# A change to a kernel

A Trainium2 kernel in raw Bass. Each change is traced through the code before it is run; then its result is given, and at the end why.

## The inputs

From the reference program:

~~~python
kernel_name = 'mk_lm_tower_d1_tok_ids1024_r4_0f86dd'
~~~

The reference program's inputs, by name, type and shape:

~~~text
x: int32 [2, 2048]
L0_tok_weight: float32 [256, 50257]
L0_tok_bias: float32 [256]
L0_attn_norm_g: float32 [256]
L0_attn_norm_b: float32 [256]
L0_attn_Wq: float32 [256, 1024]
L0_attn_Wkv: float32 [256, 2048]
L0_attn_q_scale: float32 [64]
L0_attn_k_scale: float32 [64]
L0_attn_null_kv: float32 [16, 4, 64]
L0_attn_Wout: float32 [1024, 256]
L0_ffn_gate_w: float32 [8, 256]
L0_ffn_lb_bias: float32 [8]
L0_ffn_w1: float32 [8, 256, 256]
L0_ffn_w2: float32 [8, 256, 256]
L0_ffn_cfc: float32 [256, 256]
L0_ffn_cproj: float32 [256, 256]
~~~

## The kernel

This version passes the check below. Parts that the changes do not touch are left out, as marked.

~~~python
import concourse.bass as bass
from concourse import mybir
from contextlib import ExitStack
def lm_tower_kernel(nc, x, table, tok_bias, norm_g, norm_b, Wq, Wkv, q_scale, k_scale, null_kv, Wout,
                    gate_w, lb_bias, w1, w2, cfc, cproj, out):
    fp32, fp16, bf16 = mybir.dt.float32, mybir.dt.float16, mybir.dt.bfloat16
    i32, u32 = mybir.dt.int32, mybir.dt.uint32
    ALU = mybir.AluOpType
    ACT = mybir.ActivationFunctionType
    AX = mybir.AxisListType
    NB, N = x.shape
    V, D = table.shape
    DH = q_scale.shape[0]
    H = Wq.shape[1] // DH
    NN = null_kv.shape[1] // 2
    E, HF = w1.shape[0], w1.shape[2]
    C = D // 128
    FC = HF // 128
    T = N // 128
    G = 4
    GW = G * 128
    NG = T // G
    NP = H // 2
    NK = N + NN
    TK = T + 1
    PG = T // 2 + 1
    EA = E + 1
    PAIRS = NB * NP
    start = 2.0 ** -0.5
    SLOPE = [start * start ** i for i in range(H)]
    QK_SCALE = 8.0
    LN_EPS = 1e-5
    NEG = -1e30
    ROWS = (64, 0)
    SPAN = (slice(0, 65), slice(0, 128))
    blocks = []
    for ig in range(NG):
        for jt in range(G * ig + G + 1):
            rows = 128 if jt < G * ig + G else NN
            blocks.append((ig, jt, rows, max(128 * (jt - G * ig) - NN, 0)))
# ... lines 41 to 46 stand in the diff
        widths = [512] * a + ([256, 258] if it % G == G - 1 else [128 * (it % G) + 128 + NN])
        k0 = 0
        for c, w in enumerate(widths):
            units.append((it, c, k0, w, c == len(widths) - 1))
            k0 += w
    UNITS = len(units)
# ... lines 53 to 67 stand in the diff
    def embed(b, t0, step):
# ... lines 69 to 81 stand in the diff
        for s in range(TK):
            s0 = t0 + step * s
            at(s0, "proj", t, s)
# ... lines 85 to 101 stand in the diff
            at(s0, "scores_a", t, n)
            at(s0 + 0.6, "max", t, n)
            if n in last_unit:
                ig = last_unit.index(n)
                at(s0 + 0.9, "shift", t, ig)
                at(s0 + 1.7, "turn_shift", t, ig)
                at(s0 + 2.3, "keep_shift", t, ig)
                at(s0 + 2.4, "put_shift", t, ig)
# ... lines 110 to 138 stand in the diff
                at(s + 3.5 + 0.8 * (u % 2), "store_y", b, u)
                at(s + 5.4 + 0.8 * (u % 2), "logits", b, u)
# ... lines 141 to 158 left out
    at(-46, "null_sum")
    at(-45, "null_root")
# ... lines 161 to 177 stand in the diff
            at(PAIR * (b * NP - 4) + BLKS + 3 + 2.4 * u, "gather", b, u)
        embed(b, PAIR * (b * NP - 2) + 50, 3.8)
    for b in range(NB - 1):
        gate(b, PAIR * (PAIRS - 1) + 2, 4.5)
    TAIL = PAIR * PAIRS + 14
    at(PAIR * (PAIRS - 1) + 1, "load_experts")
    gate(NB - 1, TAIL + 1, 4.5)
# ... lines 185 to 189 left out
    for _, _, kind, which in plan:
        if kind in SHARED:
# ... lines 192 to 195 left out
    with ctx:
        def sb(name, shape, dt=fp32):
            return ctx.enter_context(nc.sbuf_tensor(name, shape, dt))
        def sem(name):
            return ctx.enter_context(nc.semaphore(name))
        ident = sb("ident", [128, 128])
        ident16 = sb("ident16", [128, 128], fp16)
        mask_a = sb("mask_a", [128, 128 + NN], bf16)
        pos = sb("pos", [128, WR], fp16)
        tab_l = sb("tab_l", [128, 2, 512], bf16)
        tab_r = sb("tab_r", [128, 2, WR], bf16)
        key0 = sb("key0", [128, T, SLOTS])
        tab_k = sb("tab_k", [128, 2, T, SLOTS])
# ... lines 209 to 214 stand in the diff
        iota8 = sb("iota8", [128, E])
        bias_bc = sb("bias_bc", [128, D])
        g_col = sb("g_col", [128, C])
        b_col = sb("b_col", [128, C])
        scl = sb("scl", [128, DH])
# ... lines 220 to 225 left out
        xT = sb("xT", [128, C, NK])
        xnT = sb("xnT", [128, C, N])
        xs = sb("xs", [128, 4, D])
        xn = sb("xn", [128, 2, D])
        stats = sb("stats", [128, 4, 6])
        mv = sb("mv", [128, 3, NB, T, 2])
# ... lines 232 to 241 stand in the diff
        rnorm = sb("rnorm", [128, 2, 4])
        tqk = sb("tqk", [128, 2, 512])
        blk = sb("blk", [128, 2, 1152], fp16)
        STK, LOW, VT = 2 * NK, 2 * NK, TK * 2 * DH
        arena = [sb(f"arena{i}", [128, STK + LOW + VT]) for i in range(2)]
        stk = [a[:, 0:STK].bitcast(fp16).rearrange("p (z a n) -> p z a n", z=2, a=2) for a in arena]
        low = [a[:, STK:STK + LOW].bitcast(fp16).rearrange("p (z a n) -> p z a n", z=2, a=2) for a in arena]
        vt = [a[:, STK + LOW:].rearrange("p (t z d) -> p t z d", z=2, d=DH) for a in arena]
# ... lines 250 to 255 left out
        mk = sb("mk", [128, 2, G, SLOTS])
        rowmax = sb("rowmax", [128, 2, G])
# ... lines 258 to 269 stand in the diff
        GATE = EA * (C * HF + FC * D)
        lg, lgb, top, topi_, topf, oh0, oh1, sig = [
# ... lines 272 to 276 left out
        def bank(b):
            return ps[:, b, :]
        def bank16(b):
            return ps[:, b, :].bitcast(fp16)
        A0, S0, O0, M0 = 0, 2, 4, 6
        c_par = sem("c_par")
        e_par = sem("e_par")
        c_pool = sem("c_pool")
# ... lines 285 to 299 stand in the diff
        xt_out = sem("xt_out")
        wqkv_in = [sem(f"wqkv_in{i}") for i in range(2)]
        wo_in = [sem(f"wo_in{i}") for i in range(2)]
        nv_in = [sem(f"nv_in{i}") for i in range(2)]
        proj_done = sem("proj_done")
        sq_ready = sem("sq_ready")
        v_read = sem("v_read")
        p_read = sem("p_read")
# ... lines 308 to 320 stand in the diff
        ta_done = sem("ta_done")
        nk_in = sem("nk_in")
        low_in = [sem(f"low_in{i}") for i in range(PG)]
        tab_ready = sem("tab_ready")
        a_ready = sem("a_ready")
        a_read = sem("a_read")
        max_ready = sem("max_ready")
        aug_ready = sem("aug_ready")
        aug_tr = sem("aug_tr")
        aug_kept = sem("aug_kept")
# ... lines 331 to 333 left out
        exp_done = sem("exp_done")
# ... lines 335 to 341 stand in the diff
        yt_out = sem("yt_out")
# ... lines 343 to 348 left out
        h2_ready = sem("h2_ready")
# ... lines 350 to 356 stand in the diff
            if n > 0:
                eng.wait_ge(s, n)
        def shared_of(kind, *which):
            return bank(M0 + shared[(kind, which)][0] % 2)
# ... lines 361 to 364 left out
        def _(sp):
# ... lines 366 to 380 left out
            wo_v = Wout.rearrange("(n p) d -> n p d", p=128)
            def load_proj(t):
                p, r = t % NP, t % 2
                need(sp, proj_done, TK * (t - 1))
                sp.dma_start(wqkv[:, r, :, 0:128], wq_v[:, :, p, :]).then_inc(wqkv_in[r], 16)
                sp.dma_start(wqkv[:, r, :, 128:256], wkv_v[:, :, 0, p, :]).then_inc(wqkv_in[r], 16)
# ... lines 387 to 401 stand in the diff
                sp.dma_start(vt[r][0:NN, 0, :, :], nv[:, p, :, 1, :]).then_inc(nv_in[r], 16)
            def copy_low(t, g):
                r = t % 2
                sp.wait_ge(ta_done, PG * t + g + 1)
                if g == 0:
                    sp.wait_ge(nk_in, t + 1)
# ... lines 408 to 433 left out
            for _, _, kind, which in plan:
# ... lines 435 to 438 left out
                elif kind == "null_v":
                    null_v(*which)
                elif kind == "copy_low":
# ... lines 442 to 449 stand in the diff
                    store(*which)
            sp.wait_ge(stored, 16 * NB * NG)
        @block.gpsimd
        def _(pool):
            n = [0]
            def made(ins):
                n[0] += 1
                ins.then_inc(c_pool, 1)
                pool.wait_ge(c_pool, n[0])
            made(pool.memset(ident[:, :], 0.0))
# ... lines 460 to 466 stand in the diff
                pool.indirect_dma_start(h[:, b, u, :], None, table[:, :],
                                        bass.IndirectOffsetOnAxis(ap=idx[:, b, u:u + 1], axis=0),
                                        bounds_check=V - 1, oob_is_err=False).then_inc(gathered[b * T // 2 + u // 2], 16)
            def constants():
                made(pool.memset(mask_a[:, :], 0.0))
# ... lines 472 to 477 stand in the diff
                                        pattern=[[1, 128]], channel_multiplier=-1))
                ok = dict(allow_small_or_imprecise_dtypes=True)
                made(pool.iota(key_pos[:, :], pattern=[[128, TK]], base=-128 * (T - G), channel_multiplier=1, **ok))
# ... lines 481 to 493 left out
                pool.tensor_tensor(null_sq[:, :], null_k[:, :], null_k[:, :], ALU.mult).then_inc(null_sq_ready, 1)
            def null_root():
                pool.wait_ge(null_n_ready, 1)
                pool.tensor_scalar(null_n[:, :], null_n[:, :], 1e-24, None, ALU.max).then_inc(null_r_ready, 1)
                pool.wait_ge(null_r_ready, 1)
                pool.tensor_tensor(null_n[:, :], null_n[:, :], minus_half[0:H * NN, 0:1], ALU.pow).then_inc(null_r_ready, 1)
            def root(k, b, e):
# ... lines 501 to 507 stand in the diff
                n = TK * t + s
                rows, c0 = (128, 0) if s < T else (NN, 2)
                pool.wait_ge(ssq_ready, n + 1)
                pool.tensor_scalar(nsq[0:rows, s % 2, c0:4], ssq[0:rows, s % 2, c0:4], 1e-24, None, ALU.max).then_inc(nsq_ready, 1)
# ... lines 512 to 550 stand in the diff
                if kind == "constants":
# ... lines 552 to 558 left out
                elif kind in ("root1", "root2", "root3"):
# ... lines 560 to 569 stand in the diff
                act.wait_ge(null_turned, 1)
                nc.scalar.activation(null_ka[:, :], shared16_of("null_turn")[:, 0:H * NN], ACT.Copy).then_inc(null_ready, 1)
            def store_x(b, u):
                src = shared_of("turn_x", b, u)
                act.wait_ge(xt_ready, T * b + u + 1)
                act.wait_ge(c_par, 16 * NPAR)
                nc.scalar.activation(xT[:, :, NN + 128 * u:NN + 128 * u + 128], src[:, 0:C * 128].rearrange("p (c n) -> p c n", c=C), ACT.Copy)
                for c in range(C):
                    last = nc.scalar.activation(xnT[:, c, 128 * u:128 * u + 128], src[:, (C + c) * 128:(C + c + 1) * 128], ACT.Identity,
                                                bias=b_col[:, c:c + 1], scale=g_col[:, c:c + 1])
                last.then_inc(xt_out, 1)
            def square(t, s):
                n = TK * t + s
                rows, c0 = (128, 0) if s < T else (NN, 128)
                p = shared_of("proj", t, s)
                act.wait_ge(proj_done, n + 1)
                need(act, ssq_ready, n - 1)
# ... lines 587 to 596 stand in the diff
                                         tqk[:, g % 2, :].rearrange("p (z e d) -> p z e d", z=2, d=DH), ACT.Copy).then_inc(hi_ready, 1)
                else:
                    nc.scalar.activation(blk[0:NN, g % 2, 512:768].rearrange("p (e z d) -> p e z d", z=2, d=DH)[:, :, 1, :],
                                         tqk[0:NN, g % 2, 256:384].rearrange("p (e d) -> p e d", d=DH), ACT.Copy).then_inc(hi_ready, 1)
            def keep(t, g):
                r = t % 2
                src = shared16_of("turn", t, g)
# ... lines 604 to 608 left out
                else:
                    nc.scalar.activation(stk[r][:, 1, :, N:NK], src[:, 512:1024].rearrange("p (a n) -> p a n", a=2)[:, :, 0:NN],
                                         ACT.Copy).then_inc(ta_done, 1)
                if g == 0:
                    p = t % NP
                    act.wait_ge(ta_done, PG * t + 1)
# ... lines 615 to 623 stand in the diff
                if n >= PB:
                    on_dve, count = summed[n - PB]
# ... lines 626 to 644 stand in the diff
                                     shared_of("turn_y", b, u)[:, 0:C * 128].rearrange("p (c n) -> p c n", c=C),
                                     ACT.Copy).then_inc(yt_out, 1)
            def sigmoid(b):
                act.wait_ge(lg_ready, T * (b + 1))
                nc.scalar.activation(sig[:, :, :], lg[:, :, :], ACT.Exp, scale=-1.0).then_inc(ex_ready, 1)
# ... lines 650 to 655 left out
            for _, _, kind, which in plan:
# ... lines 657 to 660 left out
                elif kind == "high":
# ... lines 662 to 671 stand in the diff
                    store_y(*which)
# ... lines 673 to 679 left out
        def _(dve):
# ... lines 681 to 685 left out
            def link(ins):
                dve.wait_ge(chain, step(ins))
# ... lines 688 to 731 left out
            def ssq_(t, s):
                n = TK * t + s
                rows, c0 = (128, 0) if s < T else (NN, 2)
                dve.wait_ge(sq_ready, n + 1)
                need(dve, nsq_ready, n - 1)
                nc.vector.tensor_reduce(ssq[0:rows, s % 2, c0:4], sq[0:rows, s % 2, 64 * c0:256].rearrange("p (a d) -> p a d", d=DH),
# ... lines 738 to 752 stand in the diff
                    nc.vector.tensor_tensor(
                        blk[:, g % 2, DH:960].rearrange("p (z e d) -> p z e d", z=2, d=DH)[:, :, 0:7:2, :],
                        tqk[:, g % 2, :].rearrange("p (z e d) -> p z e d", z=2, d=DH),
                        blk[:, g % 2, :].rearrange("p (z e d) -> p z e d", z=2, d=DH)[:, :, 0:7:2, :],
                        ALU.subtract).then_inc(blk_ready, 1)
                else:
                    b2 = blk[0:NN, g % 2, 512:768].rearrange("p (e z d) -> p e z d", z=2, d=DH)
                    nc.vector.tensor_tensor(b2[:, :, 0, :], tqk[0:NN, g % 2, 256:384].rearrange("p (e d) -> p e d", d=DH),
                                            b2[:, :, 1, :], ALU.subtract).then_inc(blk_ready, 1)
# ... lines 762 to 769 stand in the diff
                    nc.vector.tensor_tensor_reduce(bank(A0 + hd)[:, 0:w], bank(A0 + hd)[:, 0:w], tab, 1.0, NEG, ALU.add, ALU.max,
                                                   mx[:, hd, it, c:c + 1]).then_inc(a_read, 1)
            def shift(t, ig):
                k = NG * t + ig
                its = slice(G * ig, G * ig + G)
                dve.wait_ge(a_read, 2 * (UNITS * t + last_unit[ig] + 1))
# ... lines 776 to 780 left out
                nc.vector.tensor_tensor(aug[:, k % 2, :, :], tab_g[:, :, its], rowmax[:, :, :], ALU.subtract).then_inc(aug_ready, 1)
            def keep_shift(t, ig):
# ... lines 783 to 785 left out
                    dve.wait_ge(aug_in[(k - 2) % NG], 32 * ((k - 2) // NG + 1))
# ... lines 787 to 822 stand in the diff
                dve.wait_ge(xt_ready, NB * T)
                need(dve, yt_ready, b * T + 2 * e - 2)
                for u in (2 * e, 2 * e + 1):
                    nc.vector.tensor_scalar(xs[:, u % 4, :], h[:, b, u, :], mv[:, 2, b, u, 0:1], rstd[:, 2, b, u:u + 1],
                                            ALU.subtract, ALU.mult).then_inc(y_ready, 1)
# ... lines 828 to 860 left out
            def add_y(b, m, k):
# ... lines 862 to 865 left out
                for s in range(2):
                    u = G * ig + 2 * k + s
                    last = nc.vector.scalar_tensor_tensor(out=h[:, b, u, :], in0=bank(A0 + n % 2)[:, s * D:s * D + D],
                                                          scalar=wmoe[:, b, u, e:e + 1], in1=h[:, b, u, :], op0=ALU.mult, op1=ALU.add)
                last.then_inc(h2_added, 1)
            for _, _, kind, which in plan:
# ... lines 872 to 877 left out
                elif kind == "add_o":
# ... lines 879 to 886 stand in the diff
                    unit(*which)
                elif kind == "low":
# ... lines 889 to 912 left out
        def _(pe):
            mm = nc.tensor.matmul
            tr = nc.tensor.transpose
            def shared_bank(kind, *which):
                k = shared[(kind, which)][0]
                if k >= 2:
                    before, count = shared_users[k - 2]
                    pe.wait_ge(RELEASE[before], count)
                return M0 + k % 2
# ... lines 922 to 963 left out
            def scores_a(t, n):
                it, c, k0, w, diag = units[n]
# ... lines 966 to 969 left out
                for i in range(2):
                    half = slice(DH * i, DH * i + DH)
                    mm(bank(A0 + i)[:, 0:w], l[half, 0, i, 128 * it:128 * it + 128], l[half, 1, i, k0:k0 + w],
                       start=True, stop=True).then_inc(a_ready, 1)
            def turn_shift(t, ig):
                k = NG * t + ig
                pe.wait_ge(aug_ready, k + 1)
# ... lines 977 to 983 stand in the diff
                    pe.wait_ge(aug_in[ig], 32 * (t + 1))
                    pe.wait_ge(ta_done, PG * t + min(2 * ig + 3, PG))
                    pe.wait_ge(nk_in, t + 1)
                    for g in range(min(2 * ig + 3, PG)):
                        pe.wait_ge(low_in[g], (64 if g < PG - 1 else 32) * (t + 1))
# ... lines 989 to 997 left out
                last = mm(dst[0:rows, 0:w], l[SPAN[hd], 1, hd, j], l[SPAN[hd], 0, hd, q], start=False, stop=not diag)
                if diag:
                    mw = min(128 - m0, w)
# ... lines 1001 to 1030 stand in the diff
                for c in range(C):
                    last = tr(bank(k)[:, c * 128:c * 128 + 128], xs[:, u % 4, c * 128:c * 128 + 128], ident[:, :])
                last.then_inc(yt_ready, 1)
            def logits(b, u):
                pe.wait_ge(yt_out, T * b + u + 1)
                k = shared_bank("logits", b, u)
                for c in range(C):
                    last = mm(bank(k)[:, 0:E], yT[b][:, c, 128 * u:128 * u + 128], gw[:, c, :], start=(c == 0), stop=(c == C - 1))
                last.then_inc(gate_ready, 1)
            def first(b, m):
                n = EA * NG * b + m
                e, ig = divmod(m, NG)
# ... lines 1043 to 1049 stand in the diff
                for f in range(FC):
                    for c in range(C):
                        last = mm(bank(S0 + 2 * (n % 2) + f), w1s[:, e, c, f * 128:f * 128 + 128], yT[b][:, c, ig * GW:ig * GW + GW],
                                  start=(c == 0), stop=(c == C - 1))
                last.then_inc(h1_ready, 1)
# ... lines 1055 to 1119 left out
~~~

## The check

Each version is built for the chip and then run in the instruction-level simulator with its race detector on. The run must end, and the outputs must be finite and agree with the reference within bounds. A version can fail by a data race, a semaphore race, a deadlock, NaN or inf, wrong values, a read of memory that it has not written, or a refusal by the build. The simulator fills memory that was never written with NaN and refuses most reads of bytes that still belong to an earlier tile.

## Change 1, to the kernel above

~~~diff
--- before.py
+++ after.py
@@ -41,6 +41,8 @@
     BLKS = len(blocks)
     PAIR = 2 * BLKS
     last_block = [max(m for m in range(BLKS) if blocks[m][0] == ig) for ig in range(NG)]
+    def block_of(m):
+        return (m % 2, *blocks[m // 2])
     units = []
     for it in range(T):
         a = it // G
@@ -53,15 +55,20 @@
     SLOTS = NG + 1
     last_unit = [max(n for n in range(UNITS) if units[n][0] // G == ig) for ig in range(NG)]
     WR = 512 + NN
-    def side(m):
-        return m % 2 if blocks[m % BLKS][0] else 0
     PB = 6
-    DVE_SUMS = ()
+    AB = 3
+    DVE_SUMS = ((NG - 1, 1),)
     summed, so_far = [], [0, 0]
     for n in range(PAIRS * PAIR):
-        on_dve = blocks[n % BLKS][0] in DVE_SUMS
-        so_far[on_dve] += 1
+        hd, ig, jt, _, _ = block_of(n % PAIR)
+        on_dve = (ig, hd) in DVE_SUMS
+        adds = jt > 0 or ig == 0
+        so_far[on_dve] += adds
         summed.append((on_dve, so_far[on_dve]))
+    for n in range(PAIRS * PAIR):
+        hd, ig, jt, _, _ = block_of(n % PAIR)
+        if jt == 0 and ig > 0:
+            summed[n] = summed[n + 2]
     plan = []
     def at(time, kind, *which):
         plan.append((round(time, 4), len(plan), kind, which))
@@ -69,13 +76,13 @@
         for e in range(T // 2):
             s = t0 + step * e
             at(s, "embed", b, e)
-            at(s + 1.0, "root1", b, e)
-            at(s + 2.0, "norm1", b, e)
-            at(s + 3.4, "root2", b, e)
-            at(s + 4.4, "norm2", b, e)
+            at(s + 0.6, "root1", b, e)
+            at(s + 1.8, "norm1", b, e)
+            at(s + 2.4, "root2", b, e)
+            at(s + 3.6, "norm2", b, e)
             for u in (2 * e, 2 * e + 1):
-                at(s + 5.4 + 0.8 * (u % 2), "turn_x", b, u)
-                at(s + 5.9 + 0.8 * (u % 2), "store_x", b, u)
+                at(s + 4.6 + 0.8 * (u % 2), "turn_x", b, u)
+                at(s + 5.1 + 0.8 * (u % 2), "store_x", b, u)
     def project(t, t0, step):
         at(t0 - 60, "load_proj", t)
         at(t0 + 40, "load_out", t)
@@ -85,17 +92,16 @@
             at(s0 + 0.5, "square", t, s)
             at(s0 + 1.2, "ssq", t, s)
             at(s0 + 1.3, "inv_norm", t, s)
-            at(s0 + 2.9, "unit", t, s)
-            at(s0 + 3.0, "scale_k", t, s)
+            at(s0 + 2.6, "unit", t, s)
             if s == 0:
-                at(s0 + 3.1, "null_v", t)
+                at(s0 + 2.7, "null_v", t)
             if s % 2 == 1 or s == T:
                 g = s // 2
-                at(s0 + 4.2, "high", t, g)
-                at(s0 + 5.0, "low", t, g)
-                at(s0 + 6.0, "turn", t, g)
-                at(s0 + 6.5, "keep", t, g)
-                at(s0 + 6.6, "copy_low", t, g)
+                at(s0 + 3.5, "high", t, g)
+                at(s0 + 4.3, "low", t, g)
+                at(s0 + 5.3, "turn", t, g)
+                at(s0 + 5.8, "keep", t, g)
+                at(s0 + 5.9, "copy_low", t, g)
     def maxima(t, t0, step):
         for n in range(UNITS):
             s0 = t0 + step * n
@@ -110,29 +116,24 @@
     wout_from = [-1000.0]
     def attend(t, t0):
         for m in range(PAIR):
-            s0 = t0 + m - 0.9 * (m % 2)
-            at(s0, "scores", t, m)
-            at(s0 + 0.5, "exp", t, m)
-            at(s0 + 1.4, "sum_p", t, m)
+            at(t0 + m - 0.9 * (m % 2), "scores", t, m)
+            at(t0 + m - 0.9 * (m % 2) + 0.5, "exp", t, m)
+            at(t0 + m - 0.9 * (m % 2) + 1.4, "sum_p", t, m)
             at(t0 + (m | 1) + 1.9, "values", t, m)
-        for hd in range(2):
-            for ig in range(NG):
-                e0 = t0 + ((hd * BLKS + last_block[ig]) | 1)
-                at(e0 + 2.4, "keep_o", t, hd, ig)
-                at(e0 + 2.6, "sums", t, hd, ig)
-                at(e0 + 3.1, "keep_l", t, hd, ig)
-                at(e0 + 3.2, "turn_l", t, hd, ig)
-                at(e0 + 6.0, "inv_l", t, hd, ig)
-                for k in range(G):
-                    w0 = max(e0 + 6.3, wout_from[0] + 2)
-                    wout_from[0] = w0
-                    at(w0, "wout", t, hd, ig, k)
-                    at(w0 + 0.6, "add_o", t, hd, ig, k)
+        for ig in range(NG):
+            e0 = t0 + 2 * last_block[ig] + 1
+            at(e0 + 2.6, "sums", t, ig)
+            at(e0 + 3.2, "divide", t, ig)
+            for k in range(G):
+                w0 = max(e0 + 5.3, wout_from[0] + 2)
+                wout_from[0] = w0
+                at(w0, "wout", t, ig, k)
+                at(w0 + 0.6, "add_o", t, ig, k)
     def gate(b, t0, step):
         for e in range(T // 2):
             s = t0 + step * e
             at(s, "norm3", b, e)
-            at(s + 1.0, "root3", b, e)
+            at(s + 0.8, "root3", b, e)
             at(s + 2.0, "norm_y", b, e)
             for u in (2 * e, 2 * e + 1):
                 at(s + 3.0 + 0.8 * (u % 2), "turn_y", b, u)
@@ -161,17 +162,13 @@
     at(-44, "null_unit")
     at(-43, "null_turn")
     at(-42, "null_keep")
-    at(-30, "tables", 0)
-    project(0, -44, 1.6)
-    maxima(0, -17, 0.9)
+    project(0, -45, 1.6)
+    maxima(0, -20, 0.9)
     for t in range(1, PAIRS):
-        project(t, PAIR * (t - 1) + 1.6, 3.2)
-        at(PAIR * t - 66.5 if t > 1 else 27, "tables", t)
-        if t > 1:
-            maxima(t, PAIR * t - 59.5, 1.85)
-        else:
-            maxima(t, 32, 1.75)
+        project(t, PAIR * t - 70, 5.0)
+        maxima(t, PAIR * t - 34, 1.85)
     for t in range(PAIRS):
+        at(PAIR * t - 38 if t else -25, "tables", t)
         attend(t, PAIR * t)
     for b in range(1, NB):
         for u in range(T):
@@ -209,6 +206,7 @@
         tab_g = sb("tab_g", [128, 2, T])
         mask_b = sb("mask_b", [128, 128], bf16)
         slopes = sb("slopes", [128, H])
+        back = sb("back", [128, H])
         key_pos = sb("key_pos", [128, TK])
         btab = sb("btab", [128, H, TK])
         group_pos = sb("group_pos", [128, T])
@@ -232,10 +230,8 @@
         var = sb("var", [128, 3, NB, T])
         rstd = sb("rstd", [128, 3, NB, T])
         minus_half = sb("minus_half", [128, 4])
-        eps = sb("eps", [128, 2])
         wqkv = sb("wqkv", [128, 2, C, 3 * 128])
-        wo = sb("wo", [128, 2, 2, D])
-        raw = sb("raw", [128, 2, 256])
+        wo = sb("wo", [128, 2, D])
         sq = sb("sq", [128, 2, 256])
         ssq = sb("ssq", [128, 2, 4])
         nsq = sb("nsq", [128, 2, 4])
@@ -258,12 +254,10 @@
         aug = sb("aug", [128, 2, 2, G], fp16)
         augs = sb("augs", [2 * G, 2, 128], fp16)
         probs = sb("probs", [128, PB, GW])
-        acc = sb("acc", [128, 2, GW])
-        ones = sb("ones", [128, 32])
+        acc = sb("acc", [128, AB, GW])
+        ones = sb("ones", [128, DH])
         otf = sb("otf", [128, 2, GW])
-        l_row = low[1][96:97, 0, 0, 0:4 * GW].bitcast(fp32).rearrange("o (z n) -> o z n", z=2)
-        l_col = sb("l_col", [128, 2, G])
-        rl = sb("rl", [128, 2, G])
+        rl = sb("rl", [128, GW])
         null_k, null_sq = [arena[1][0:H * NN, DH * i:DH * i + DH] for i in range(2)]
         k_scl = arena[1][:, 4 * DH:5 * DH]
         null_blk = arena[1][0:H * NN, 2 * DH:3 * DH].bitcast(fp16).rearrange("p (a d) -> p a d", a=2)
@@ -285,15 +279,15 @@
         c_dve = sem("c_dve")
         null_sq_ready = sem("null_sq_ready")
         null_n_ready = sem("null_n_ready")
-        null_r_ready = sem("null_r_ready")
         null_u_ready = sem("null_u_ready")
         null_turned = sem("null_turned")
+        nsq_ready = sem("nsq_ready")
+        var_eps = [sem(f"var_eps{i}") for i in range(3)]
         null_ready = sem("null_ready")
         chain = sem("chain")
         idx_in = sem("idx_in")
         gathered = [sem(f"gathered{i}") for i in range(NB * T // 2)]
         var_ready = [sem(f"var_ready{i}") for i in range(3)]
-        var_eps = [sem(f"var_eps{i}") for i in range(3)]
         rstd_ready = [sem(f"rstd_ready{i}") for i in range(3)]
         x_ready = sem("x_ready")
         xt_ready = sem("xt_ready")
@@ -308,13 +302,11 @@
         sum_dve = sem("sum_dve")
         sum_pool = sem("sum_pool")
         l_ready = sem("l_ready")
-        l_read = sem("l_read")
-        l_in = [sem(f"l_in{i}") for i in range(2)]
+        rl_ready = sem("rl_ready")
         ssq_ready = sem("ssq_ready")
-        nsq_ready = sem("nsq_ready")
         rnorm_ready = sem("rnorm_ready")
         qk_read = sem("qk_read")
-        scaled = sem("scaled")
+        null_r_ready = sem("null_r_ready")
         hi_ready = sem("hi_ready")
         blk_ready = sem("blk_ready")
         tr_done = sem("tr_done")
@@ -335,7 +327,6 @@
         pv_done = sem("pv_done")
         o_read = sem("o_read")
         w_ready = sem("w_ready")
-        rl_ready = sem("rl_ready")
         w_added = sem("w_added")
         y_ready = sem("y_ready")
         yt_ready = sem("yt_ready")
@@ -350,7 +341,7 @@
         h2_added = sem("h2_added")
         stored = sem("stored")
         NPAR = 8
-        RELEASE = {"proj": p_read, "sums": l_read, "turn_shift": aug_kept, "wout": w_added, "turn": ta_done,
+        RELEASE = {"proj": p_read, "sums": rl_ready, "turn_shift": aug_kept, "wout": w_added, "turn": ta_done,
                    "turn_x": xt_out, "turn_y": yt_out, "logits": lg_ready, "null_turn": null_ready}
         POOL_FIRST, POOL_ALL = [0], [0]
         def need(eng, s, n):
@@ -387,15 +378,8 @@
                 sp.dma_start(wqkv[:, r, :, 256:384], wkv_v[:, :, 1, p, :]).then_inc(wqkv_in[r], 16)
             def load_out(t):
                 p, r = t % NP, t % 2
-                need(sp, w_ready, 2 * T * (t - 1))
-                for hd in range(2):
-                    for half in (slice(0, DH), slice(DH, 128)):
-                        sp.dma_start(wo[half, r, hd, :], wo_v[p, DH * hd:DH * hd + DH, :]).then_inc(wo_in[r], 16)
-            def turn_l(t, hd, ig):
-                o = (2 * t + hd) * NG + ig
-                sp.wait_ge(l_read, o + 1)
-                need(sp, rl_ready, o - 1)
-                sp.dma_start(l_col[:, o % 2, :], l_row[:, o % 2, :]).then_inc(l_in[o % 2], 16)
+                need(sp, w_ready, T * (t - 1))
+                sp.dma_start(wo[:, r, :], wo_v[p, :, :]).then_inc(wo_in[r], 16)
             def null_v(t):
                 p, r = t % NP, t % 2
                 sp.wait_ge(v_read, TK * t + 1)
@@ -442,8 +426,6 @@
                     copy_low(*which)
                 elif kind == "put_shift":
                     put_shift(*which)
-                elif kind == "turn_l":
-                    turn_l(*which)
                 elif kind == "load_experts":
                     load_experts()
                 elif kind == "store":
@@ -460,7 +442,6 @@
             made(pool.affine_select(out=ident[:, :], in_=ident[:, :], compare_op=ALU.not_equal, fill=1.0, base=0,
                                     pattern=[[-1, 128]], channel_multiplier=1))
             made(pool.memset(minus_half[:, :], -0.5))
-            made(pool.memset(eps[:, :], LN_EPS))
             made(pool.tensor_copy(ident16[:, :], ident[:, :]))
             POOL_FIRST[0] = n[0]
             def gather(b, u):
@@ -472,6 +453,7 @@
                 made(pool.memset(mask_b[:, :], 0.0))
                 for i in range(H):
                     made(pool.memset(slopes[:, i:i + 1], SLOPE[i]))
+                    made(pool.memset(back[:, i:i + 1], -SLOPE[i] * WR))
                 made(pool.affine_select(out=mask_a[:, :], in_=mask_a[:, :], compare_op=ALU.is_ge, fill=NEG, base=NN,
                                         pattern=[[-1, 128 + NN]], channel_multiplier=1))
                 made(pool.affine_select(out=mask_b[:, :], in_=mask_b[:, :], compare_op=ALU.is_ge, fill=NEG, base=0,
@@ -501,7 +483,7 @@
                 n = b * T // 2 + e + 1
                 us = slice(2 * e, 2 * e + 2)
                 pool.wait_ge(var_ready[k], n)
-                pool.tensor_tensor(var[:, k, b, us], mv[:, k, b, us, 1], eps[:, :], ALU.add).then_inc(var_eps[k], 1)
+                pool.tensor_scalar(var[:, k, b, us], mv[:, k, b, us, 1], LN_EPS, None, ALU.add).then_inc(var_eps[k], 1)
                 pool.wait_ge(var_eps[k], n)
                 pool.tensor_tensor(rstd[:, k, b, us], var[:, k, b, us], minus_half[:, 0:2], ALU.pow).then_inc(rstd_ready[k], 1)
             def inv_norm(t, s):
@@ -512,39 +494,24 @@
                 pool.wait_ge(nsq_ready, n + 1)
                 need(pool, qk_read, n - 1)
                 pool.tensor_tensor(rnorm[0:rows, s % 2, c0:4], nsq[0:rows, s % 2, c0:4], minus_half[0:rows, c0:4], ALU.pow).then_inc(rnorm_ready, 1)
-            def scale_k(t, s):
-                g, rows = s // 2, 128 if s < T else NN
-                k = tqk[0:rows, g % 2, 256 + 128 * (s % 2):384 + 128 * (s % 2)]
-                pool.wait_ge(qk_read, TK * t + s + 1)
-                k = k.rearrange("p (a d) -> p a d", a=2)
-                pool.tensor_tensor(k, k, scl[0:rows, :].unsqueeze(1).to_broadcast([rows, 2, DH]), ALU.mult).then_inc(scaled, 1)
-            def tables(t):
-                need(pool, a_read, 2 * UNITS * t)
-                need(pool, aug_ready, NG * t)
-                for hd in range(2):
-                    slope = slopes[:, 2 * (t % NP) + hd:2 * (t % NP) + hd + 1]
-                    pool.tensor_scalar(tab_l[:, hd, :], pos[:, 0:512], slope, None, ALU.mult).then_inc(tab_ready, 1)
-                    pool.tensor_scalar(tab_r[:, hd, :], pos[:, :], -float(WR), slope, ALU.add, ALU.mult).then_inc(tab_ready, 1)
-                    pool.tensor_scalar(tab_k[:, hd, :, :], key0[:, :, :], slope, None, ALU.mult).then_inc(tab_ready, 1)
-                    pool.tensor_scalar(tab_g[:, hd, :], group_pos[:, :], slope, None, ALU.mult).then_inc(tab_ready, 1)
-                pool.wait_ge(tab_ready, 10 * t + 8)
-                for hd in range(2):
-                    pool.tensor_tensor(tab_r[:, hd, WR - 128 - NN:], tab_r[:, hd, WR - 128 - NN:], mask_a[:, :], ALU.add).then_inc(tab_ready, 1)
             def sum_p(t, m):
                 n = PAIR * t + m
-                ig, jt, rows, c0 = blocks[m % BLKS]
-                o = (2 * t + m // BLKS) * NG + ig
+                hd, ig, jt, rows, c0 = block_of(m)
                 on_dve, count = summed[n]
-                if on_dve:
+                if on_dve or (ig > 0 and jt == 0):
                     return
-                a = acc[0:rows, o % 2, c0:GW]
+                i = 2 * (NG * t + ig) + hd
+                a = acc[0:rows, i % AB, c0:GW]
+                p = probs[0:rows, n % PB, 0:GW - c0]
                 pool.wait_ge(exp_done, n + 1)
                 need(pool, sum_pool, count - 1)
-                if jt == 0:
-                    need(pool, l_ready, o - 1)
-                    pool.tensor_copy(a, probs[0:rows, n % PB, 0:GW - c0]).then_inc(sum_pool, 1)
+                if jt == (1 if ig else 0):
+                    need(pool, l_ready, (i - AB) // 2 + 1)
+                if ig == 0 and jt == 0:
+                    pool.tensor_copy(a, p).then_inc(sum_pool, 1)
                 else:
-                    pool.tensor_tensor(a, a, probs[0:rows, n % PB, 0:GW - c0], ALU.add).then_inc(sum_pool, 1)
+                    first = ig > 0 and jt == 1
+                    pool.tensor_tensor(a, probs[0:rows, (n - 2) % PB, 0:GW] if first else a, p, ALU.add).then_inc(sum_pool, 1)
             for _, _, kind, which in plan:
                 if kind == "sum_p":
                     sum_p(*which)
@@ -560,10 +527,6 @@
                     root(int(kind[4]) - 1, *which)
                 elif kind == "inv_norm":
                     inv_norm(*which)
-                elif kind == "scale_k":
-                    scale_k(*which)
-                elif kind == "tables":
-                    tables(*which)
         @block.scalar
         def _(act):
             def null_keep():
@@ -587,10 +550,11 @@
                 nc.scalar.activation(sq[0:rows, s % 2, c0:256], p[0:rows, c0:256], ACT.Square).then_inc(sq_ready, 1)
                 need(act, pv_done, PAIR * (t - 1))
                 nc.scalar.activation(vt[t % 2][0:rows, s, :, :], p[0:rows, 256:384].rearrange("p (a d) -> p a d", a=2), ACT.Copy).then_inc(v_read, 1)
-                need(act, qk_read, n - 1)
-                nc.scalar.activation(raw[0:rows, s % 2, c0:256], p[0:rows, c0:256], ACT.Copy).then_inc(p_read, 1)
+                need(act, blk_ready, PG * t + s // 2 - 1)
+                nc.scalar.activation(tqk[0:rows, s // 2 % 2, :].rearrange("p (z u n) -> p z u n", z=2, u=2)[:, c0 // 128:2, s % 2, :],
+                                     p[0:rows, c0:256].rearrange("p (z n) -> p z n", n=128), ACT.Copy).then_inc(p_read, 1)
             def high(t, g):
-                act.wait_ge(scaled, TK * t + min(2 * g + 2, TK))
+                act.wait_ge(qk_read, TK * t + min(2 * g + 2, TK))
                 need(act, tr_done, PG * t + g - 1)
                 if g < PG - 1:
                     nc.scalar.activation(blk[:, g % 2, :].rearrange("p (z e d) -> p z e d", z=2, d=DH)[:, :, 0:7:2, :],
@@ -615,9 +579,9 @@
                     nc.scalar.activation(stk[r][:, 1, :, 0:NN], null_ka[:, 2 * NN * p:2 * NN * (p + 1)].rearrange("p (a n) -> p a n", a=2),
                                          ACT.Copy).then_inc(nk_in, 1)
             def exp(t, m):
-                ig, jt, rows, c0 = blocks[m % BLKS]
+                hd, ig, jt, rows, c0 = block_of(m)
                 n, w = PAIR * t + m, GW - c0
-                hh = 2 * (t % NP) + m // BLKS
+                hh = 2 * (t % NP) + hd
                 z = jt - G * ig + T - G
                 act.wait_ge(s_ready, n + 1)
                 need(act, pv_done, n - PB + 1)
@@ -626,19 +590,18 @@
                     act.wait_ge(sum_dve if on_dve else sum_pool, count)
                 nc.scalar.activation(probs[0:rows, n % PB, 0:w], bank(S0 + n % 2)[0:rows, 0:w], ACT.Exp,
                                      bias=btab[0:rows, hh, z:z + 1]).then_inc(exp_done, 1)
-            def keep_o(t, hd, ig):
-                o = (2 * t + hd) * NG + ig
-                act.wait_ge(pv_done, PAIR * t + BLKS * hd + last_block[ig] + 1)
-                need(act, w_ready, G * (o - 1))
-                rows = 128 if ig else DH
-                nc.scalar.activation(otf[0:rows, o % 2, :], bank(O0 + o % 2)[0:rows, :], ACT.Copy).then_inc(o_read, 1)
-            def keep_l(t, hd, ig):
-                o = (2 * t + hd) * NG + ig
-                act.wait_ge(l_ready, o + 1)
-                if o >= 2:
-                    act.wait_ge(l_in[o % 2], 16 * (o // 2))
-                nc.scalar.activation(l_row[:, o % 2, :].rearrange("o (p k) -> o k p", k=G),
-                                     shared_of("sums", t, hd, ig)[0:1, :].rearrange("o (k p) -> o k p", k=G), ACT.Copy).then_inc(l_read, 1)
+            def tables(t):
+                if t == 0:
+                    act.wait_ge(c_pool, POOL_ALL[0])
+                need(act, a_read, 2 * UNITS * t)
+                need(act, aug_ready, NG * t)
+                for hd in range(2):
+                    hh = 2 * (t % NP) + hd
+                    slope = slopes[:, hh:hh + 1]
+                    nc.scalar.activation(tab_l[:, hd, :], pos[:, 0:512], ACT.Copy, scale=slope).then_inc(tab_ready, 1)
+                    nc.scalar.activation(tab_r[:, hd, :], pos[:, :], ACT.Identity, bias=back[:, hh:hh + 1], scale=slope).then_inc(tab_ready, 1)
+                    nc.scalar.activation(tab_k[:, hd, :, :], key0[:, :, :], ACT.Copy, scale=slope).then_inc(tab_ready, 1)
+                    nc.scalar.activation(tab_g[:, hd, :], group_pos[:, :], ACT.Copy, scale=slope).then_inc(tab_ready, 1)
             def store_y(b, u):
                 act.wait_ge(yt_ready, T * b + u + 1)
                 nc.scalar.activation(yT[b][:, :, 128 * u:128 * u + 128],
@@ -662,10 +625,8 @@
                     high(*which)
                 elif kind == "keep":
                     keep(*which)
-                elif kind == "keep_o":
-                    keep_o(*which)
-                elif kind == "keep_l":
-                    keep_l(*which)
+                elif kind == "tables":
+                    tables(*which)
                 elif kind == "store_x":
                     store_x(*which)
                 elif kind == "store_y":
@@ -738,15 +699,17 @@
                                         AX.X, ALU.add).then_inc(ssq_ready, 1)
             def unit(t, s):
                 n, g = TK * t + s, s // 2
-                rows, z0 = (128, 0) if s < T else (NN, 1)
+                rows = 128 if s < T else NN
                 dve.wait_ge(rnorm_ready, n + 1)
                 dve.wait_ge(p_read, n + 1)
-                need(dve, blk_ready, PG * t + g - 1)
-                nc.vector.tensor_tensor(
-                    tqk[0:rows, g % 2, :].rearrange("p (z u a d) -> p z u a d", z=2, u=2, a=2)[:, z0:2, s % 2, :, :],
-                    raw[0:rows, s % 2, 128 * z0:256].rearrange("p (z a d) -> p z a d", a=2, d=DH),
-                    rnorm[0:rows, s % 2, 2 * z0:4].rearrange("p (z a) -> p z a", a=2).unsqueeze(3).to_broadcast([rows, 2 - z0, 2, DH]),
-                    ALU.mult).then_inc(qk_read, 1)
+                q, k = [tqk[0:rows, g % 2, 256 * z + 128 * (s % 2):256 * z + 128 * (s % 2) + 128].rearrange("p (a d) -> p a d", d=DH)
+                        for z in range(2)]
+                if s < T:
+                    nc.vector.tensor_tensor(q, q, rnorm[0:rows, s % 2, 0:2].unsqueeze(2).to_broadcast([rows, 2, DH]), ALU.mult)
+                for hd in range(2):
+                    last = nc.vector.scalar_tensor_tensor(out=k[:, hd, :], in0=k[:, hd, :], scalar=rnorm[0:rows, s % 2, 2 + hd:3 + hd],
+                                                          in1=scl[0:rows, :], op0=ALU.mult, op1=ALU.mult)
+                last.then_inc(qk_read, 1)
             def low_(t, g):
                 dve.wait_ge(hi_ready, PG * t + g + 1)
                 if g < PG - 1:
@@ -762,8 +725,10 @@
             def max_(t, n):
                 it, c, k0, w, diag = units[n]
                 if n == 0:
-                    dve.wait_ge(tab_ready, 10 * (t + 1))
+                    dve.wait_ge(tab_ready, 8 * (t + 1))
                     need(dve, mk_ready, NG * t)
+                    for hd in range(2):
+                        link(nc.vector.tensor_tensor(tab_r[:, hd, WR - 128 - NN:], tab_r[:, hd, WR - 128 - NN:], mask_a[:, :], ALU.add))
                 for hd in range(2):
                     tab = tab_r[:, hd, WR - w:] if diag else tab_l[:, hd, 0:w]
                     dve.wait_ge(a_ready, 2 * (UNITS * t + n) + hd + 1)
@@ -787,36 +752,39 @@
                 nc.vector.tensor_copy(augs[:, k % 2, :], shared16_of("turn_shift", t, ig)[0:2 * G, 0:128]).then_inc(aug_kept, 1)
             def sum_p(t, m):
                 n = PAIR * t + m
-                ig, jt, rows, c0 = blocks[m % BLKS]
-                o = (2 * t + m // BLKS) * NG + ig
+                hd, ig, jt, rows, c0 = block_of(m)
                 on_dve, count = summed[n]
-                if not on_dve:
+                if not on_dve or (ig > 0 and jt == 0):
                     return
-                a = acc[0:rows, o % 2, c0:GW]
+                i = 2 * (NG * t + ig) + hd
+                a = acc[0:rows, i % AB, c0:GW]
+                p = probs[0:rows, n % PB, 0:GW - c0]
                 dve.wait_ge(exp_done, n + 1)
                 need(dve, sum_dve, count - 1)
-                if jt == 0:
-                    need(dve, l_ready, o - 1)
-                    nc.vector.tensor_copy(a, probs[0:rows, n % PB, 0:GW - c0]).then_inc(sum_dve, 1)
+                if jt == (1 if ig else 0):
+                    need(dve, l_ready, (i - AB) // 2 + 1)
+                if ig == 0 and jt == 0:
+                    nc.vector.tensor_copy(a, p).then_inc(sum_dve, 1)
                 else:
-                    nc.vector.tensor_tensor(a, a, probs[0:rows, n % PB, 0:GW - c0], ALU.add).then_inc(sum_dve, 1)
-            def inv_l(t, hd, ig):
-                o = (2 * t + hd) * NG + ig
-                dve.wait_ge(l_in[o % 2], 16 * (o // 2 + 1))
-                need(dve, w_added, G * (o - 1))
-                nc.vector.reciprocal(rl[:, o % 2, :], l_col[:, o % 2, :]).then_inc(rl_ready, 1)
-            def add_o(t, hd, ig, k):
-                o = (2 * t + hd) * NG + ig
-                n = o * G + k
+                    first = ig > 0 and jt == 1
+                    nc.vector.tensor_tensor(a, probs[0:rows, (n - 2) % PB, 0:GW] if first else a, p, ALU.add).then_inc(sum_dve, 1)
+            def divide(t, ig):
+                o = NG * t + ig
+                dve.wait_ge(l_ready, o + 1)
+                nc.vector.reciprocal(rl[:, :], shared_of("sums", t, ig)[:, :]).then_inc(rl_ready, 1)
+                dve.wait_ge(rl_ready, o + 1)
+                dve.wait_ge(pv_done, PAIR * t + 2 * last_block[ig] + 2)
+                need(dve, w_ready, G * (o - 1))
+                nc.vector.tensor_tensor(otf[:, o % 2, :], bank(O0 + o % 2), rl[:, :], ALU.mult).then_inc(o_read, 1)
+            def add_o(t, ig, k):
+                n = (NG * t + ig) * G + k
                 it, b = G * ig + k, t // NP
-                src = shared_of("wout", t, hd, ig, k)
+                src = shared_of("wout", t, ig, k)
                 dve.wait_ge(w_ready, n + 1)
-                dve.wait_ge(rl_ready, o + 1)
                 need(dve, w_added, n - T + 1)
-                nc.vector.scalar_tensor_tensor(out=h[:, b, it, :], in0=src[:, 0:D], scalar=rl[:, o % 2, k:k + 1],
-                                               in1=h[:, b, it, :], op0=ALU.mult, op1=ALU.add).then_inc(w_added, 1)
+                nc.vector.tensor_tensor(h[:, b, it, :], src[:, 0:D], h[:, b, it, :], ALU.add).then_inc(w_added, 1)
             def norm3(b, e):
-                need(dve, w_added, (b + 1) * NP * 2 * T)
+                need(dve, w_added, (b + 1) * NP * T)
                 stats_of(2, b, e, [h[:, b, 2 * e + u, :] for u in range(2)])
             def norm_y(b, e):
                 dve.wait_ge(rstd_ready[2], b * T // 2 + e + 1)
@@ -879,8 +847,8 @@
                     add_o(*which)
                 elif kind == "sum_p":
                     sum_p(*which)
-                elif kind == "inv_l":
-                    inv_l(*which)
+                elif kind == "divide":
+                    divide(*which)
                 elif kind == "ssq":
                     ssq_(*which)
                 elif kind == "unit":
@@ -977,7 +945,7 @@
                 z = shared_bank("turn_shift", t, ig)
                 tr(bank16(z)[0:2 * G, 0:128], aug[:, k % 2, :, :].rearrange("p a u -> p (a u)"), ident16[:, :]).then_inc(aug_tr, 1)
             def scores(t, m):
-                hd, (ig, jt, rows, c0) = m // BLKS, blocks[m % BLKS]
+                hd, ig, jt, rows, c0 = block_of(m)
                 n, w = PAIR * t + m, GW - c0
                 s, l = stk[t % 2], low[t % 2]
                 if jt == 0:
@@ -1001,30 +969,32 @@
                     last = mm(dst[0:rows, 0:mw], ident16[0:rows, 0:rows], mask_b[0:rows, m0:m0 + mw], start=False, stop=True)
                 last.then_inc(s_ready, 1)
             def values(t, m):
-                hd, (ig, jt, rows, c0) = m // BLKS, blocks[m % BLKS]
-                n, o = PAIR * t + m, (2 * t + m // BLKS) * NG + ig
+                hd, ig, jt, rows, c0 = block_of(m)
+                n, o = PAIR * t + m, NG * t + ig
                 if jt == 0:
                     pe.wait_ge(nv_in[t % 2], 16 * (t // 2 + 1))
                     pe.wait_ge(v_read, TK * t + min(G * ig + G + 1, TK))
                     need(pe, o_read, o - 1)
                 pe.wait_ge(exp_done, n + 1)
-                z = side(m)
-                mm(bank(O0 + o % 2)[DH * z:DH * z + DH, c0:GW], vt[t % 2][0:rows, jt, hd, :], probs[0:rows, n % PB, 0:GW - c0],
-                   start=(jt <= (1 if ig else 0)), stop=(jt >= G * ig + G - (1 if ig else 0))).then_inc(pv_done, 1)
-            def sums(t, hd, ig):
-                on_dve, count = summed[PAIR * t + BLKS * hd + last_block[ig]]
-                pe.wait_ge(sum_dve if on_dve else sum_pool, count)
-                z = shared_bank("sums", t, hd, ig)
-                mm(bank(z)[0:32, :], ones[:, :], acc[:, ((2 * t + hd) * NG + ig) % 2, :], start=True, stop=True).then_inc(l_ready, 1)
-            def wout(t, hd, ig, k):
-                o, r = (2 * t + hd) * NG + ig, t % 2
+                mm(bank(O0 + o % 2)[DH * hd:DH * hd + DH, c0:GW], vt[t % 2][0:rows, jt, hd, :], probs[0:rows, n % PB, 0:GW - c0],
+                   start=(jt == 0), stop=(jt == G * ig + G)).then_inc(pv_done, 1)
+            def sums(t, ig):
+                m = 2 * last_block[ig]
+                for n in (PAIR * t + m, PAIR * t + m + 1):
+                    on_dve, count = summed[n]
+                    pe.wait_ge(sum_dve if on_dve else sum_pool, count)
+                z = shared_bank("sums", t, ig)
+                for hd in range(2):
+                    last = mm(bank(z)[DH * hd:DH * hd + DH, :], ones[:, :], acc[:, (2 * (NG * t + ig) + hd) % AB, :], start=True, stop=True)
+                last.then_inc(l_ready, 1)
+            def wout(t, ig, k):
+                o, r = NG * t + ig, t % 2
                 if k == 0:
                     pe.wait_ge(o_read, o + 1)
-                    if hd == 0 and ig == 0:
-                        pe.wait_ge(wo_in[r], 64 * (t // 2 + 1))
-                z = shared_bank("wout", t, hd, ig, k)
-                rows = 128 if ig else DH
-                mm(bank(z)[:, 0:D], otf[0:rows, o % 2, 128 * k:128 * k + 128], wo[0:rows, r, hd, :], start=True, stop=True).then_inc(w_ready, 1)
+                    if ig == 0:
+                        pe.wait_ge(wo_in[r], 16 * (t // 2 + 1))
+                z = shared_bank("wout", t, ig, k)
+                mm(bank(z)[:, 0:D], otf[:, o % 2, 128 * k:128 * k + 128], wo[:, r, :], start=True, stop=True).then_inc(w_ready, 1)
             def turn_y(b, u):
                 pe.wait_ge(y_ready, T * b + u + 1)
                 k = shared_bank("turn_y", b, u)
@@ -1043,7 +1013,7 @@
                 if n == 0:
                     pe.wait_ge(e_par, 64)
                     pe.wait_ge(exp_done, PAIR * PAIRS)
-                    pe.wait_ge(o_read, 2 * NG * PAIRS)
+                    pe.wait_ge(o_read, NG * PAIRS)
                 if m == 0:
                     pe.wait_ge(yt_out, T * (b + 1))
                 need(pe, hid_ready, n - 1)
~~~

### Trace

1. The diff in order.
 - `block_of` makes blocks head-interleaved. `side` goes, `AB = 3` and `DVE_SUMS = ((NG - 1, 1),)` arrive, and `summed` gets shared entries.
 - Plan times: `embed`, `project`, `attend`, `gate`, `tables` and `maxima` move; `keep_o`, `keep_l`, `turn_l`, `inv_l` and `scale_k` go; `divide` arrives.
 - Buffers: `back` is new, `raw`, `eps`, `l_row` and `l_col` go; `wo`, `acc`, `ones` and `rl` are reshaped.
 - Semaphores: `l_read`, `l_in` and `scaled` go; `RELEASE["sums"]` becomes `rl_ready`.
 - SP: `load_out` is one DMA. Pool: `scale_k` and `tables` leave. ACT: `square` writes `tqk`, `tables` arrives.
 - DVE: `unit` works in place, `max_` adds the mask, `divide` is new. PE: `values`, `sums` and `wout` cover both heads.

2. Sizes. The old plan needs `maxima(1, 32, 1.75)` to end before `maxima(2, PAIR * 2 - 59.5)`. T=8 gives PAIR=28 and puts the second at -3.5, out of order; T=16 gives NG=4, BLKS=5+9+13+17=44, PAIR=88, UNITS=44, and 116.5 after 109. That fits T=16 (N=2048 from the inputs), TK=17, PG=9, NN=2 (from the 258).

3. Does the sharing of probs slots hold? For ig>0, jt=1 reads `probs[(n-2)%6]`; with interleaving n-2 is jt=0 of the same head. `summed[n] = summed[n + 2]` makes exp n+6 wait for that add. Both blocks have c0=0 and 128 rows, so the first add fills the whole acc slot. That holds.

4. acc slots: i=3 reuses slot 0 and waits l_ready (0)//2+1=1, the sums of o=0. i=4 waits 1; i=5 waits 2, the sums of o=1, which read slot 2. i=2 waits 0, its slot being fresh. The increment is on the second matmul, and the Trainium skill's TensorE page has matmuls complete in program order. Every reuse is guarded.

5. PSUM: `values` writes `DH * hd` halves of bank O0+o%2. Two open groups share the bank, each with `start=(jt == 0)`. The Trainium skill's PSUM page has first_mm clear only the quadrants written; partitions 0-63 and 64-127 are different quadrants. `need(pe, o_read, o - 1)` covers bank reuse. `sums` uses the same split, with `ones` of 64 columns.

6. `divide`: reciprocal PSUM to rl, then `dve.wait_ge(rl_ready, o + 1)` before reading rl; the product has one PSUM input. pv_done PAIR*t+2*last_block+2 covers both heads. otf reuse waits w_ready G*(o-1), which is wout of o-2. `wo_in` counts 16 per load, 16*(t//2+1). `add_o` waits n-T+1, the previous pair's add to the same row. Counts agree.

7. `square` writes tqk slot g%2 after `need(act, blk_ready, PG * t + s // 2 - 1)`. PG=9 is odd, so g=0 of pair t reuses the slot of g=8 of t-1, and the wait stops at 9t-1, one short. Is `low_(t-1, 8)` still reading? ACT's `keep(t-1, 8)` at 88t-72.2 precedes `square(t, 0)` at 88t-69.5, and keep consumes the transpose that needs blk_ready 9t. The wait inside keep is left out, but a copy of that transposed bank has to come after it. Nothing printed fails here.

8. `tables` on ACT: `back` and `slopes` come through c_pool POOL_ALL; 8 increments per pair match `8 * (t + 1)`. Rewriting waits a_read 2*UNITS*t and aug_ready NG*t; maxima(t-1) ends near 88t-41.5, before 88t-38. The mask add is linked. `scores_a` waits are left out; the groups each unit needs by column are kept in time (it=5 at 88t-21 against keep g=3 at 88t-29.2).

9. Now the moved projections. Old `project(t, PAIR * (t - 1) + 1.6, 3.2)`: the last pair of batch b-1, t=b*NP-1, ran from base+1.6 to base+52.8, with base=88*(b*NP-2). New `project(t, PAIR * t - 70, 5.0)`: base+18 to base+18+80=base+98. The unchanged line `embed(b, PAIR * (b * NP - 2) + 50, 3.8)` starts at base+50.

10. What does embed overwrite? `store_x` writes `xT[:, :, NN + 128 * u:...]` and `xnT[:, c, 128 * u:...]`; both are `sb("xT", [128, C, NK])` and `sb("xnT", [128, C, N])`, with no batch index. Old turn_x began at base+50+5.4=55.4, after the last proj at 52.8. New turn_x begins at base+54.6 and the last (u=15) is at base+50+26.6+5.4=82.0.

11. By tile. u=0: turn base+54.6, while proj s=0 and s=1 were at 18 and 23: already read. u=10: e=5, turn at 73.6; proj s=11 at 73: still earlier. u=12: e=6, turn at 50+22.8+4.6=77.4, store at 77.9; proj s=12 of the old batch at 18+60=78. So PE issues the transpose of tile 12 before the old batch's matmuls that read tile 12. u=15: turn 82, old proj s=15 only at 93.

12. Does a wait order them? `store_x` waits `xt_ready, T * b + u + 1` and `c_par` only. xt_ready comes from turn_x, which follows old proj s=11 on PE but precedes s=12. So it says nothing of s=12..16. The waits of proj and turn_x are left out; a proj wait on the previous batch's xt_out count is long met. The shared-bank release can hold proj s=12 only for the user two places back, and turn_x of u=12 sits at most a user or so in front; no printed line ties proj(t-1, 12) to store_x(b, 12).

13. Could `need(act, ssq_ready, ...)` or `proj_done` stop it? Those sit in `square`, after proj. ACT's own order places store_x(b, 12) at 77.9, before square of s=12 at 78.5. ACT therefore writes xT and xnT tile 12 while PE reads the columns for the previous batch, and whichever goes first, later tiles (13 to 16) are projected from the wrong batch. A left-out wait by turn_x on all old proj_done would instead stall PE on its own later work.

14. This needs NB of at least 2, which the gather and embed loops over `range(1, NB)` and the `gate` split before TAIL are timed for. The rest of the arithmetic checks. The forecast is an unordered write of xT/xnT by ACT against PE reads, reported as a race before any value comparison; wrong values or a hang are the lesser alternatives.

Verdict before the run: it fails with a data race (chance of passing: 14 in 100).

### Result

The version failed with a data race.

~~~text
RaceCondition: Single-core race (core 0)
WRITE(xT) without proper synchronization with prior op READ(xT) which is PE instruction #4051, but this WRITE is only synchronized with PE instructions through #4048.
Prior Instruction I-33602 :  PE Matmult out=[dt.float32@ps_set+3712:[[4096, 128], [1, 256]]] in=[dt.float32@wqkv_set+896:[[1536, 128], [1, 256]], dt.float32@xT_set+1536:[[4100, 128], [1, 128]]] start_tensor_calc=True stop_tensor_calc=False tile_size=(128, 128) tile_position=(0, 0) 
Current Instruction I-10090 : ACT Activation wait:S[c_par]>=128 out=[dt.float32@xT_set+1538:[[4100, 128], [2050, 2], [1, 128]]] in=[dt.float32@ps_set+3072:[[4096, 128], [1, 256]], 0, 1, 0] func=ActivationFunctionType.Copy 
~~~

## Trying a fix

Steps 9 to 13 found it. The ACT write at `xT_set+1538` is `store_x` with u=12; PE #4051 reads from 1536, proj s=12. The repair must order `turn_x` of u after proj s=u+1: the two `NN` columns also reach it. Delaying `embed` keeps the new projection times and every wait.

~~~diff
--- before.py
+++ after.py
@@ -174,5 +174,5 @@
         for u in range(T):
             at(PAIR * (b * NP - 4) + BLKS + 3 + 2.4 * u, "gather", b, u)
-        embed(b, PAIR * (b * NP - 2) + 50, 3.8)
+        embed(b, PAIR * (b * NP - 2) + 70, 3.8)
     for b in range(NB - 1):
         gate(b, PAIR * (PAIRS - 1) + 2, 4.5)
~~~

Old proj s=u+1 comes at base+23+5u, the last at base+98. `turn_x` of u=12 now comes at 97.4, u=13 at 98.2 and u=15 at 102, each after its proj, so `xt_ready` covers the reads. `store_x` ends at 102.5, before the new batch's proj at 106. The shift reorders users of the shared banks, but their release gaps stay. Second-batch and tail code, such as the left-out `load_experts`, has not been shown clean and is the main risk. Chance of passing: 82 in 100.

The patched version passed the check.

The pass confirms that the later `embed` cures the race. It does so by plan order on PE together with the unchanged `xt_ready` wait: `store_x` still has no wait on `proj_done`. "The repair must order `turn_x`" is stronger than the race asks: the write in `store_x` must follow the reads. The try also relies on a left-out wait of the next batch's `proj` for `store_x`, since plan times alone order nothing between two engines. The pass also lifts the doubt over the second batch, the tail and the left-out `load_experts` in this check; the patched version was not run on a chip.

## Why change 1 failed

The rule comes from the message: a write must be synchronized with the prior read. Before the change plan order gave that: the last old `proj` stood at base+52.8, before the first `turn_x` at base+55.4, so the `xt_ready` wait covered every read. A chip would be harmed: the Trainium skill's architecture page says engines run in parallel and synchronize only through semaphores, so later `proj` steps could read the wrong batch.

The trace in hindsight. Steps 9 to 11 hold, with 77.4 for `turn_x` 12, 77.9 for its store and 78 for `proj` 12. Step 11 omits that u=11 (store at 74.9) also touches columns 1536 and 1537, which `proj` 12 reads at 78. Step 12 rests on left-out `proj` and `turn_x` waits, and its "at most a user or so in front" is a guess; the race shows that none ordered this pair. The printed shapes (step 2050, row 4100) settle NK=2050, so T=16 as in step 2, and the race implies a second batch, which step 14 needs. The patched version passed with only the time of `embed` changed, so the check found no second fault behind this one.

To carry over. When a change moves when a shared buffer is read, check each later writer of that buffer, the untouched ones too: by the plan order within each engine, by every wait that links the engines, and with any offset between the writer's tiles and the reader's.
